# A change to a kernel

A Trainium2 kernel in raw Bass. Each change is traced through the code before it is run; then its result is given, and at the end why.

## The inputs

The reference program's inputs, by name, type and shape:

~~~text
L0_attn_x: float32 [2, 1024, 256]
L0_attn_Wq: float32 [256, 256]
L0_attn_Wk: float32 [64, 256]
L0_attn_Wv: float32 [64, 256]
L0_attn_Wo: float32 [256, 256]
L0_attn_bo: float32 [256]
L0_attn_q_norm_w: float32 [16]
L0_attn_k_norm_w: float32 [16]
L0_ffn_ln_gamma: float32 [256]
L0_ffn_ln_beta: float32 [256]
L0_ffn_spline_bases: float32 [64, 4, 16]
L0_ffn_spline_slopes: float32 [64, 4, 16]
L0_ffn_output_scale: float32 [64]
~~~

## The kernel

This version passes the check below. Parts that the changes do not touch are left out, as marked.

~~~python
from contextlib import ExitStack
import concourse.bass as bass
from concourse import mybir
import numpy as np
P = 128
B, T, C = 2, 1024, 256
NTOK = B * T
NT = NTOK // P
TB = T // P
H, G = 16, 4
D = C // H
R = H // G
HG = H + G
SLOTS = P // D
QKW = (H + G) * D
PROJ = QKW + G * D
VW = 32
SOFT_CAP = 50.0
MASKED = float(np.exp(np.float64(-SOFT_CAP)))
SCORE_SCALE = 1.0 / (np.sqrt(D) * SOFT_CAP)
RMS_EPS = 1e-6
LN_EPS = 1e-5
TILES, SLICE, GRID, CLUSTERS = 64, 4, 16, 8
PER = TILES // CLUSTERS
FG = 4
NF = NT // FG
BIG = 3.0e38
UMAX = float(np.float32(1.0 - 1e-6))
RSQRT_MAGIC = 1597463007.0
PRING = 4
ORING = 4
UNITS = [(s, kb) for s in range(NT) for kb in range(s % TB + 1)]
NU = len(UNITS)
LAST = [max(u for u, (s, _) in enumerate(UNITS) if s == t) for t in range(NT)]
PLAN = {
    -1: [("norm_a", 0, 1), ("tables",), ("norm_a", 1, 3), ("norm_b", 0, 1), ("turn", 0, 1), ("norm_b", 1, 3), ("project", 0),
         ("rope_a", 0, 1), ("turn", 1, 1), ("project", 1), ("rope_b", 0, 1), ("slopes",), ("signs",), ("rope_a", 1, 1),
         ("turn", 2, 2), ("project", 2), ("rope_b", 1, 1)],
    0: [("norm_a", 4, 4), ("project", 3), ("rope_a", 2, 2)],
    1: [("norm_b", 4, 4), ("rope_b", 2, 2), ("turn", 4, 2)],
    2: [("project", 4)],
    3: [("project", 5), ("rope_a", 4, 2), ("rope_b", 4, 2), ("turn", 6, 2)],
    4: [("project", 6)],
    5: [("project", 7), ("rope_a", 6, 2), ("rope_b", 6, 2)],
    7: [("suffix", 0)],
    8: [("norm_a", 8, 4)],
    9: [("norm_b", 8, 4), ("turn", 8, 2)], 10: [("project", 8)], 11: [("project", 9), ("rope_a", 8, 2)],
    12: [("rope_b", 8, 2)],
    13: [("turn", 10, 2)], 14: [("project", 10), ("ffn_a", 0)], 15: [("project", 11), ("rope_a", 10, 2)],
    16: [("rope_b", 10, 2)],
    17: [("ffn_b", 0), ("norm_a", 12, 4)],
    18: [("norm_b", 12, 4), ("turn", 12, 2)], 19: [("project", 12)], 20: [("project", 13), ("rope_a", 12, 2)],
    21: [("rope_b", 12, 2)],
    22: [("turn", 14, 2)], 23: [("project", 14), ("ffn_c", 0)], 24: [("project", 15), ("rope_a", 14, 2)],
    25: [("rope_b", 14, 2)],
    26: [("suffix", 1), ("ffn_d", 0)], 27: [("ffn_a", 1)], 28: [("ffn_e", 0)],
    29: [("ffn_b", 1)], 31: [("ffn_c", 1)], 33: [("ffn_d", 1)], 35: [("ffn_e", 1), ("ffn_a", 2)],
    36: [("ffn_b", 2)], 38: [("ffn_c", 2)], 40: [("ffn_d", 2)], 42: [("ffn_e", 2), ("ffn_a", 3)],
    43: [("ffn_b", 3)], 45: [("ffn_c", 3)], 47: [("ffn_d", 3)], 49: [("ffn_e", 3)],
    50: [("extremes",)], 51: [("extremes_row",)], 52: [("ffn_grid",)],
}
def plan(u, *task):
    PLAN.setdefault(u, []).append(task)
for _f, _u in enumerate((6, 10, 27, 30)):
    plan(_u, "base", _f)
_free = 8
for _s in range(NT):
    _free = max(_free, LAST[_s] + 3)
    if _free + 2 < NU:
        for _k, _name in enumerate(("out_norm", "out_turn", "out_project")):
            plan(_free + _k, _name, _s)
        _free += 2
    else:
        for _name in ("out_norm", "out_turn", "out_project"):
            plan(NU + 1, _name, _s)
for _f, _u in ((3, 53), (0, 56), (1, 59), (2, 62)):
    plan(_u, "pick_turn", _f)
    plan(_u + 1, "pick", _f)
PLAN = {u: PLAN[u] for u in sorted(PLAN)}
TASKS = [t for ts in PLAN.values() for t in ts]
FRONT = ("turn", "project", "suffix")
BACK = ("signs", "out_norm", "out_turn", "out_project", "extremes", "extremes_row", "pick_turn", "pick")
FRONT_USES = [t for t in TASKS if t[0] in FRONT]
BACK_USES = [t for t in TASKS if t[0] in BACK]
STATS = [t for t in TASKS if t[0] in ("norm_a", "ffn_a")]
ROPES = [t for t in TASKS if t[0] == "rope_a"]
MVRING = 4
PICKS = [t[1] for t in TASKS if t[0] == "pick"]
EARLY_F = tuple(f for f in range(NF) if TASKS.index(("pick", f)) < TASKS.index(("out_project", FG * f)))
assert all(f in EARLY_F or TASKS.index(("pick", f)) > TASKS.index(("out_project", FG * f + FG - 1)) for f in range(NF))
V_GAMMA, V_BETA, V_BO, V_KEY, V_GRID = 0, C, 2 * C, 3 * C, 3 * C + TILES
V_ALL = 3 * C + TILES + GRID
def build(nc, x, wproj, wo, vectors, tables, wnorm, grid_rows, ident, out):
    f32, bf16, i32 = mybir.dt.float32, mybir.dt.bfloat16, mybir.dt.int32
    ALU = mybir.AluOpType
    ACT = mybir.ActivationFunctionType
    X = mybir.AxisListType.X
    ctx = ExitStack()
    with ctx:
        def sb(name, shape, dt=f32):
            return ctx.enter_context(nc.sbuf_tensor(name, shape, dt))
        def pb(name, shape, dt=f32):
            return ctx.enter_context(nc.psum_tensor(name, shape, dt))
        def sem(name):
            return ctx.enter_context(nc.semaphore(name))
        xs = sb("xs", [P, NT, C])
        xn = sb("xn", [P, NT, C])
        xf = xn
        xnT = sb("xnT", [P, 2, 2, P])
# ... lines 110 to 112 left out
        tab = sb("tab", [P, TB, 2, 2, D])
        tab_raw = sb("tab_raw", [P, TB, 2, D])
        wn = sb("wn", [P, 2, 2, D])
        rows = sb("rows", [TILES, 2 * SLICE * GRID + 1])
        idn = sb("idn", [P, P])
        masked = sb("masked", [P, P])
        raw = sb("raw", [P, 2, QKW])
        rot = sb("rot", [P, 2, 2, QKW])
        sq = sb("sq", [P, 2, QKW])
        tmp = sb("tmp", [P, 2, QKW])
        parts = sb("parts", [P, 3, 2, QKW], bf16)
        combos = sb("combos", [P, 2, HG, SLOTS, D], bf16)
        qT = sb("qT", [P, TB, H, P], bf16)
        kT = sb("kT", [P, NT, G, P], bf16)
        val = sb("val", [P, NT, G, VW])
        suffix = sb("suffix", [P, B, TB - 1, G, D + 1])
        probs = sb("probs", [P, PRING, H, P])
        oT = sb("oT", [P, ORING, G * P])
        osum = sb("osum", [P, H, D + 1])
        oinv = sb("oinv", [P, H])
        y = sb("y", [P, C])
        yT = sb("yT", [P, 2, P])
        stats = sb("stats", [P, FG, 6])
        mv = sb("mv", [P, MVRING, FG, 2])
        rstd = sb("rstd", [P, MVRING, FG])
        ssq = sb("ssq", [P, 2, 2 * HG])
        rms = sb("rms", [P, 2, 2 * HG])
        newton = sb("newton", [P, 4, 2 * HG])
# ... lines 141 to 169 left out
        front = pb("front", [P, 512])
# ... lines 171 to 177 left out
        xn_ready = sem("xn_ready")
        front_filled, front_read = sem("front_filled"), sem("front_read")
        back_filled, back_read = sem("back_filled"), sem("back_read")
        combos_ready = sem("combos_ready")
        turned = sem("turned")
        scores_ready, tanh_done, exp_done, mask_done, pv_done = (
            sem(n) for n in ("scores_ready", "tanh_done", "exp_done", "mask_done", "pv_done"))
        oacc_read = sem("oacc_read")
        dve_chain = sem("dve_chain")
        pool_chain = sem("pool_chain")
        stats_ready = sem("stats_ready")
        rstd_ready = sem("rstd_ready")
        sq_ready = sem("sq_ready")
        cos_ready = sem("cos_ready")
        ssq_ready = sem("ssq_ready")
        rms_ready = sem("rms_ready")
        normed2 = sem("normed2")
        xf_ready = sem("xf_ready")
        base_ready = sem("base_ready")
        signs_ready = sem("signs_ready")
        signed = sem("signed")
        choice_ready = sem("choice_ready")
        slice_ready = sem("slice_ready")
        lowb_ready = sem("lowb_ready")
        signs_rhs = sem("signs_rhs")
        osum_ready = sem("osum_ready")
        y_ready = sem("y_ready")
        delta_ready = sem("delta_ready")
        delta_added = sem("delta_added")
        out_done = sem("out_done")
        front_use, back_use = FRONT_USES.index, BACK_USES.index
        block = ctx.enter_context(nc.Block())
        @block.sync
        def _(sp):
            sp.dma_start(xs[:, 0:1], x[:, 0:1]).then_inc(x_in[0], 16)
            sp.dma_start(wproj_sb[:], wproj).then_inc(wproj_in, 16)
            sp.dma_start(xs[:, 1:2], x[:, 1:2]).then_inc(x_in[1], 16)
            for i in range(2, len(xchunks)):
                t0, n = xchunks[i]
                sp.dma_start(xs[:, t0:t0 + n], x[:, t0:t0 + n]).then_inc(x_in[i], 16)
            for t in range(NT):
                sp.wait_ge(combos_ready, t + 1)
                if t:
                    sp.wait_ge(turned, 32 * t)
                if t >= TB:
                    sp.wait_ge(scores_ready, LAST[t - TB] + 1)
                sp.dma_start_transpose(qT[:, t % TB], combos[:, t % 2, 0:H].rearrange("p h s d -> p (h s d)"))\
                    .then_inc(turned, 16)
# ... lines 226 to 229 left out
            for f in range(NF):
                if f not in EARLY_F:
                    sp.wait_ge(delta_added, PICKS.index(f) + 1)
                    sp.dma_start(out[:, FG * f:FG * f + FG], xs[:, FG * f:FG * f + FG]).then_inc(out_done, 16)
                    n_out += 1
# ... lines 235 to 241 left out
        def _(pool):
            nc.gpsimd.memset(masked[:], MASKED).then_inc(const_ready, 1)
            nc.gpsimd.memset(ones[:], 1.0).then_inc(const_ready, 1)
            nc.gpsimd.memset(val[:, :, :, D:VW], 0.0).then_inc(pool_chain, 1)
            pool.wait_ge(pool_chain, 1)
            nc.gpsimd.memset(val[:, :, :, D:D + 1], 1.0).then_inc(const_ready, 1)
            chain = [1]
            def link(ins):
                chain[0] += 1
                ins.then_inc(pool_chain, 1)
                pool.wait_ge(pool_chain, chain[0])
            def every(v0):
                return vec[:, v0:v0 + C].rearrange("p (o c) -> p o c", o=1).broadcast_to([P, FG, C])
            POOL = nc.gpsimd
            def rsqrt(v, n):
                g0, a, b = (newton[:, k, 0:n] for k in range(3))
                link(POOL.tensor_scalar(g0.bitcast(i32), v.bitcast(i32), -0.5, RSQRT_MAGIC, ALU.mult, ALU.add))
                for _ in range(3):
                    link(POOL.tensor_tensor(a, v, g0, ALU.mult))
                    link(POOL.tensor_tensor(b, a, g0, ALU.mult))
                    link(POOL.tensor_scalar(b, b, -0.5, 1.5, ALU.mult, ALU.add))
                    link(POOL.tensor_tensor(g0, b, g0, ALU.mult))
                return g0
            def variance(task):
                k, n = STATS.index(task), FG if task[0] == "ffn_a" else task[2]
                pool.wait_ge(stats_ready, k + 1)
                v = newton[:, 3, 0:n]
                link(POOL.tensor_scalar(v, mv[:, k % MVRING, 0:n, 1], LN_EPS, None, ALU.add))
                r = rsqrt(v, n)
                POOL.tensor_copy(rstd[:, k % MVRING, 0:n], r).then_inc(rstd_ready, 1)
            def head_rms(t0, n):
                k, m = ROPES.index(("rope_a", t0, n)), n * HG
                qk = raw[:, t0 % 2:t0 % 2 + n]
                pool.wait_ge(front_read, front_use(("project", t0 + n - 1)) + 1)
                if k:
                    pool.wait_ge(ssq_ready, k)
                POOL.tensor_tensor(sq[:, 0:n], qk, qk, ALU.mult).then_inc(sq_ready, 1)
                if k >= 2:
                    t1, n1 = ROPES[k - 2][1:]
                    pool.wait_ge(combos_ready, t1 + n1)
                if k == 0:
                    pool.wait_ge(tab_ready, 1)
                heads = qk.rearrange("p n (h d) -> p n h d", d=D)
                rv = rot[:, k % 2, 0:n].rearrange("p n (h d) -> p n h d", d=D)
                for i in range(n):
                    for w, (h0, h1) in enumerate(((0, H), (H, HG))):
                        cos = tab[:, t0 % TB + i, 0, w:w + 1, :].broadcast_to([P, h1 - h0, D])
                        last = POOL.tensor_tensor(rv[:, i, h0:h1], heads[:, i, h0:h1], cos, ALU.mult)
                last.then_inc(cos_ready, 1)
                pool.wait_ge(ssq_ready, k + 1)
                mean, r = newton[:, 3, 0:m], rms[:, k % 2, 0:m]
                link(POOL.tensor_scalar(mean, ssq[:, k % 2, 0:m], 1.0 / D, None, ALU.mult))
                g0 = rsqrt(mean, m)
                link(POOL.tensor_tensor(r, mean, g0, ALU.mult))
                POOL.tensor_scalar(r, r, RMS_EPS, None, ALU.add).then_inc(rms_ready, 1)
            for u in range(-1, NU + 2):
                if 1 <= u <= NU and UNITS[u - 1][1] == UNITS[u - 1][0] % TB:
                    pool.wait_ge(exp_done, u)
                    pr = probs[:, (u - 1) % PRING]
                    POOL.affine_select(out=pr, in_=pr, pattern=[[0, H], [1, P]], compare_op=ALU.is_ge,
                                       fill=MASKED, base=0, channel_multiplier=-1).then_inc(mask_done, 1)
                for task in PLAN.get(u, ()):
# ... lines 304 to 310 left out
                    elif kind == "base":
                        if f == 0:
                            pool.wait_ge(vec_in, 16)
                        pool.wait_ge(xn_ready, FG * f + FG)
                        link(POOL.tensor_tensor(xs[:, fs], xs[:, fs], xn[:, fs], ALU.add))
                        POOL.tensor_tensor(xs[:, fs], xs[:, fs], every(V_BO), ALU.add).then_inc(base_ready, 1)
                    elif kind == "ffn_b":
                        pool.wait_ge(normed2, f + 1)
                        link(POOL.tensor_tensor(xf[:, fs], xf[:, fs], every(V_GAMMA), ALU.mult))
                        POOL.tensor_tensor(xf[:, fs], xf[:, fs], every(V_BETA), ALU.add).then_inc(xf_ready, 1)
                    elif kind == "ffn_c":
                        pool.wait_ge(signs_ready, f + 1)
                        slopes = ss[:].rearrange("p (o t) j -> p o (t j)", o=1).broadcast_to([P, FG, C])
                        POOL.tensor_tensor(big[:], big[:], slopes, ALU.mult).then_inc(signed, 1)
                    elif kind == "ffn_d":
                        pool.wait_ge(choice_ready, f + 1)
                        POOL.tensor_tensor(big[:].rearrange("p n (t j) -> p (n t) j", j=SLICE),
                                           xf[:, fs].rearrange("p n (t j) -> p (n t) j", j=SLICE),
                                           chosen[:, fs].rearrange("p n (t o) -> p (n t) o", o=1)
                                           .broadcast_to([P, FG * TILES, SLICE]), ALU.mult).then_inc(slice_ready, 1)
                    elif kind == "out_norm":
                        s = task[1]
                        pool.wait_ge(osum_ready, s + 1)
                        ob = oinv[:].rearrange("p (h o) -> p h o", o=1).broadcast_to([P, H, D])
                        POOL.tensor_tensor(y[:].rearrange("p (h d) -> p h d", d=D), osum[:, :, 0:D], ob, ALU.mult)\
                            .then_inc(y_ready, 1)
                    elif kind == "pick":
                        pool.wait_ge(delta_ready, PICKS.index(f) + 1)
                        for i in range(FG):
                            ob = chosen[:, FG * f + i].rearrange("p (t o) -> p t o", o=1).broadcast_to([P, TILES, SLICE])
                            db = delta[:, i:i + 1].broadcast_to([P, TILES, SLICE])
                            last = POOL.tensor_tensor(big[:, i].rearrange("p (t j) -> p t j", j=SLICE), ob, db, ALU.mult)
                        link(last)
                        if f not in EARLY_F:
                            pool.wait_ge(back_read, back_use(("out_project", FG * f + FG - 1)) + 1)
                        POOL.tensor_tensor(xs[:, fs], xs[:, fs], big[:], ALU.add).then_inc(delta_added, 1)
        @block.scalar
        def _(act):
            act.dma_start(idn[:], ident).then_inc(ident_in, 16)
            act.dma_start(wn[:], wnorm).then_inc(wn_in, 16)
            act.dma_start(tab_raw[:], tables).then_inc(tab_in, 16)
            act.dma_start(vec[:], vectors).then_inc(vec_in, 16)
            act.dma_start(rows[:], grid_rows).then_inc(rows_in, 16)
# ... lines 354 to 364 left out
        def _(pe):
            def take_front(task):
                n = front_use(task)
                if n:
                    pe.wait_ge(front_read, n)
            def take_back(task):
                n = back_use(task)
                if n:
                    pe.wait_ge(back_read, n)
            def score(u):
                s, kb = UNITS[u]
                kt = s - s % TB + kb
                if kb == 0:
                    pe.wait_ge(turned, 32 * (s + 1))
                if u:
                    pe.wait_ge(tanh_done, u)
                for g in range(G):
                    last = nc.tensor.matmul(scores[:, R * g:R * g + R, :], kT[:, kt, g, :],
                                            qT[:, s % TB, R * g:R * g + R, :], start=True, stop=True)
                last.then_inc(scores_ready, 1)
            def value(u):
# ... lines 386 to 392 left out
                if u == 0:
                    pe.wait_ge(const_ready, 3)
                pe.wait_ge(front_read, front_use(("project", kt)) + 1)
                for g in range(G):
                    for r in range(R):
# ... lines 398 to 402 left out
            def do(task):
# ... lines 404 to 445 left out
                elif kind == "out_turn":
                    take_back(task)
                    pe.wait_ge(y_ready, task[1] + 1)
                    for c in range(2):
                        last = nc.tensor.transpose(back[:, P * c:P * c + P], y[:, P * c:P * c + P], idn[:])
# ... lines 451 to 484 left out
        def _(dve):
            chain = [0]
            def link(ins):
                chain[0] += 1
                ins.then_inc(dve_chain, 1)
                dve.wait_ge(dve_chain, chain[0])
            V = nc.vector
            def moments(src, t0, n, k):
                if k >= MVRING:
                    dve.wait_ge(rstd_ready, k - MVRING + 1)
                if k:
                    dve.wait_ge(stats_ready, k)
                for i in range(n):
                    last = V.bn_stats(stats[:, i], src[:, t0 + i])
                link(last)
                for i in range(n):
                    last = V.bn_aggr(mv[:, k % MVRING, i], stats[:, i])
                last.then_inc(stats_ready, 1)
            def center(src, dst, t0, n, k):
                dve.wait_ge(rstd_ready, k + 1)
                for i in range(n):
                    yield V.tensor_scalar(dst[:, t0 + i], src[:, t0 + i], mv[:, k % MVRING, i, 0:1],
                                          rstd[:, k % MVRING, i:i + 1], ALU.subtract, ALU.mult)
            def rope_a(t0, n):
                k, m, half = ROPES.index(("rope_a", t0, n)), n * HG, D // 2
                heads = raw[:, t0 % 2:t0 % 2 + n].rearrange("p n (h d) -> p n h d", d=D)
                tv = tmp[:, 0:n].rearrange("p n (h d) -> p n h d", d=D)
                for i in range(n):
                    for w, (h0, h1) in enumerate(((0, H), (H, HG))):
                        for lo, hi in ((0, half), (half, D)):
                            sin = tab[:, t0 % TB + i, 1, w:w + 1, lo:hi].broadcast_to([P, h1 - h0, half])
                            last = V.tensor_tensor(tv[:, i, h0:h1, lo:hi], heads[:, i, h0:h1, D - hi:D - lo], sin, ALU.mult)
                last.then_inc(dve_chain, 1)
                chain[0] += 1
                dve.wait_ge(sq_ready, k + 1)
                V.tensor_reduce(ssq[:, k % 2, 0:m], sq[:, 0:n].rearrange("p n (h d) -> p (n h) d", d=D), X, ALU.add)\
                    .then_inc(ssq_ready, 1)
                dve.wait_ge(dve_chain, chain[0])
                dve.wait_ge(cos_ready, k + 1)
                link(V.tensor_tensor(rot[:, k % 2, 0:n], rot[:, k % 2, 0:n], tmp[:, 0:n], ALU.add))
            def rope_b(t0, n):
                k, m = ROPES.index(("rope_a", t0, n)), n * HG
                dve.wait_ge(rms_ready, k + 1)
                inv, rr = ssq[:, k % 2, 0:m], rot[:, k % 2, 0:n]
                link(V.reciprocal(inv, rms[:, k % 2, 0:m]))
                rall = rr.rearrange("p n (h d) -> p (n h) d", d=D)
                link(V.tensor_tensor(rall, rall, inv.rearrange("p (h o) -> p h o", o=1).broadcast_to([P, m, D]), ALU.mult))
                p1, p2, p3 = (parts[:, j, 0:n] for j in range(3))
                def lay(j, q_slots, k_slots):
                    for i in range(n):
                        c = combos[:, (t0 + i) % 2]
                        for h0, h1, places in ((0, H, q_slots), (H, HG, k_slots)):
                            count = len(range(SLOTS)[places])
                            v = parts[:, j, i, D * h0:D * h1].rearrange("p (h o d) -> p h o d", o=1, d=D)
                            yield i, V.tensor_copy(c[:, h0:h1, places], v.broadcast_to([P, h1 - h0, count, D]))
                link(V.tensor_copy(p1, rr))
                V.tensor_tensor(rr, rr, p1, ALU.subtract).then_inc(dve_chain, 1)
                chain[0] += 1
                if t0 + n > 2:
                    dve.wait_ge(turned, 32 * (t0 + n - 2))
                for _ in lay(0, slice(0, 3), slice(0, 7, 3)):
                    pass
                dve.wait_ge(dve_chain, chain[0])
                link(V.tensor_copy(p2, rr))
                V.tensor_tensor(p3, rr, p2, ALU.subtract).then_inc(dve_chain, 1)
                chain[0] += 1
                for _ in lay(1, slice(3, 6), slice(1, 8, 3)):
                    pass
                dve.wait_ge(dve_chain, chain[0])
                for j, (i, ins) in enumerate(lay(2, slice(6, 8), slice(2, 6, 3))):
                    if j % 2:
                        ins.then_inc(combos_ready, 1)
            def ffn_choose(f):
                fs = slice(FG * f, FG * f + FG)
                dve.wait_ge(signed, f + 1)
                link(V.tensor_reduce(tsc[:].rearrange("p n t -> p (n t)"), big[:].rearrange("p n (t j) -> p (n t) j", j=SLICE), X, ALU.add))
                link(V.tensor_reduce(csc[:], tsc[:].rearrange("p n (c k) -> p (n c) k", k=PER), X, ALU.add))
                kc = vec[:, V_KEY:V_KEY + TILES].rearrange("p (o t) -> p o t", o=1).broadcast_to([P, FG, TILES])
                link(V.scalar_tensor_tensor(key[:], tsc[:], float(PER), kc, ALU.mult, ALU.add))
                k3 = key[:].rearrange("p n (c k) -> p (n c) k", k=PER)
                cb = csc[:].rearrange("p (c o) -> p c o", o=1).broadcast_to([P, FG * CLUSTERS, PER])
                link(V.scalar_tensor_tensor(k3, cb, float(PER * P), k3, ALU.mult, ALU.add))
                link(V.tensor_reduce(best[:], key[:], X, ALU.max))
                bb = best[:].rearrange("p (n o) -> p n o", o=1).broadcast_to([P, FG, TILES])
                V.tensor_tensor(chosen[:, fs], key[:], bb, ALU.is_equal).then_inc(choice_ready, 1)
            def ffn_extremes(f):
                fs = slice(FG * f, FG * f + FG)
                oh = chosen[:, fs]
                dve.wait_ge(slice_ready, f + 1)
# ... lines 574 to 588 left out
                if f:
                    ins = V.tensor_tensor(low[:], low[:], key[:, 0:2], ALU.min)
                    if f == NF - 1:
                        ins.then_inc(lowb_ready, 1)
                    else:
                        link(ins)
            def do(task):
# ... lines 596 to 600 left out
                if kind == "norm_a":
                    t0, n = task[1:]
                    for i, (c0, cn) in enumerate(xchunks):
                        if c0 < t0 + n and t0 < c0 + cn:
                            dve.wait_ge(x_in[i], 16)
                    moments(xs, t0, n, STATS.index(task))
                elif kind == "norm_b":
                    t0, n = task[1:]
                    for ins in center(xs, xn, t0, n, STATS.index(("norm_a", t0, n))):
                        ins.then_inc(xn_ready, 1)
                elif kind == "turn":
                    n = task[2]
                    V.tensor_copy(xnT[:, task[1] % 2:task[1] % 2 + n].rearrange("p i c t -> p (i c t)"), front[:, 0:C * n]).then_inc(front_read, 1)
                elif kind == "project":
                    t = task[1]
                    if t == 0:
                        dve.wait_ge(const_ready, 3)
                    V.tensor_copy(val[:, t, :, 0:D], front[:, QKW:PROJ].rearrange("p (g d) -> p g d", g=G))
                    V.tensor_copy(raw[:, t % 2], front[:, 0:QKW]).then_inc(front_read, 1)
                    dve.wait_ge(front_read, front_use(task) + 1)
                elif kind == "tables":
                    dve.wait_ge(wn_in, 16)
                    dve.wait_ge(tab_in, 16)
                    for k in range(2):
                        for w in range(2):
                            last = V.tensor_tensor(tab[:, :, k, w], tab_raw[:, :, k], wn[:, k, w:w + 1].broadcast_to([P, TB, D]), ALU.mult)
                    last.then_inc(tab_ready, 1)
                elif kind == "slopes":
                    dve.wait_ge(rows_in, 16)
                    half = SLICE * GRID
                    link(V.tensor_reduce(sgn[:], rows[:, half:2 * half].rearrange("k (j g) -> k j g", g=GRID), X, ALU.add))
                    link(V.tensor_scalar(sgn[:], sgn[:], 1.0 / GRID, None, ALU.mult))
                    link(V.tensor_scalar(sgn_ge[:], sgn[:], 0.0, -1.0, ALU.is_ge, ALU.add))
                    link(V.scalar_tensor_tensor(sgn[:], sgn[:], 0.0, sgn_ge[:], ALU.is_gt, ALU.add))
                    dve.wait_ge(ident_in, 16)
                    V.tensor_tensor(sdiag[:], idn[0:TILES, 0:TILES].rearrange("k (t o) -> k t o", o=1).broadcast_to([TILES, TILES, SLICE]),
                                    sgn[:].rearrange("k (o j) -> k o j", o=1).broadcast_to([TILES, TILES, SLICE]), ALU.mult).then_inc(signs_rhs, 1)
                    link(V.tensor_scalar(rows[:, 0:2 * half], rows[:, 0:2 * half], rows[:, 2 * half:2 * half + 1], None, ALU.mult))
                elif kind == "rope_a":
                    rope_a(*task[1:])
                elif kind == "rope_b":
                    rope_b(*task[1:])
                elif kind == "signs":
                    V.tensor_copy(ss[:].rearrange("p t j -> p (t j)"), back[:, 0:C]).then_inc(back_read, 1)
                elif kind == "suffix":
                    V.tensor_copy(suffix[:, task[1]].rearrange("p q g d -> p (q g d)"),
                                  front[:, 0:(TB - 1) * G * (D + 1)]).then_inc(front_read, 1)
                elif kind == "out_norm":
                    s = task[1]
                    b, qt = divmod(s, TB)
                    acc = back[:].rearrange("p (g r w) -> p g r w", g=G, w=VW)
                    dst = osum[:].rearrange("p (g r) d -> p g r d", g=G)
                    if s:
                        dve.wait_ge(y_ready, s)
                    if qt < TB - 1:
                        if qt == 0:
                            dve.wait_ge(front_read, front_use(("suffix", b)) + 1)
                        sfx = suffix[:, b, qt].rearrange("p g (o d) -> p g o d", o=1).broadcast_to([P, G, R, D + 1])
                        ins = V.tensor_tensor(dst, acc[:, :, :, 0:D + 1], sfx, ALU.add)
                    else:
                        ins = V.tensor_copy(dst, acc[:, :, :, 0:D + 1])
                    ins.then_inc(back_read, 1)
                    dve.wait_ge(back_read, back_use(task) + 1)
                    V.reciprocal(oinv[:], osum[:, :, D]).then_inc(osum_ready, 1)
                elif kind == "out_turn":
                    V.tensor_copy(yT[:].rearrange("p c t -> p (c t)"), back[:, 0:C]).then_inc(back_read, 1)
                elif kind == "out_project":
                    s = task[1]
                    dve.wait_ge(base_ready, s // FG + 1)
                    if s // FG in EARLY_F:
                        dve.wait_ge(delta_added, PICKS.index(s // FG) + 1)
                    V.tensor_tensor(xs[:, s], xs[:, s], back[:, 0:C], ALU.add).then_inc(back_read, 1)
                elif kind == "ffn_a":
                    f = task[1]
                    moments(xn, FG * f, FG, STATS.index(task))
                elif kind == "ffn_b":
                    f = task[1]
                    dve.wait_ge(base_ready, f + 1)
                    tile = next(t for t in FRONT_USES if t[0] == "turn" and t[1] + t[2] == FG * f + FG)
                    dve.wait_ge(front_filled, front_use(tile) + 1)
                    for i, ins in enumerate(center(xn, xf, FG * f, FG, STATS.index(("ffn_a", f)))):
                        if i == FG - 1:
                            ins.then_inc(normed2, 1)
                elif kind == "ffn_c":
                    f = task[1]
                    fs = slice(FG * f, FG * f + FG)
                    dve.wait_ge(xf_ready, f + 1)
                    link(V.tensor_scalar(big[:], xf[:, fs], 0.0, -1.0, ALU.is_ge, ALU.add))
                    V.scalar_tensor_tensor(big[:], xf[:, fs], 0.0, big[:], ALU.is_gt, ALU.add).then_inc(signs_ready, 1)
                elif kind == "ffn_d":
                    ffn_choose(task[1])
                elif kind == "ffn_e":
                    ffn_extremes(task[1])
                elif kind == "extremes":
                    link(V.tensor_reduce(lowc[:], back[:, 0:P], X, ALU.min))
                    V.tensor_scalar(lowb[:], masked[:], 0.0, lowc[:], ALU.mult, ALU.add).then_inc(back_read, 1)
                elif kind == "extremes_row":
                    V.tensor_copy(lowr[:].rearrange("p a t -> p (a t)"), back[:, 0:P]).then_inc(back_read, 1)
# ... lines 699 to 726 left out
                elif kind == "pick":
# ... lines 728 to 730 left out
                    if PICKS.index(f):
                        dve.wait_ge(delta_added, PICKS.index(f))
                    for a in range(2):
                        last = V.tensor_tensor(bprod[:, :, a], back[:].rearrange("p (n a m) -> p n a m", n=FG, a=2)[:, :, a],
# ... lines 735 to 739 left out
                    link(V.tensor_tensor(delta[:], bsel[:, :, 1], u16[:, fs], ALU.mult))
                    V.tensor_tensor(delta[:], delta[:], bsel[:, :, 0], ALU.add).then_inc(delta_ready, 1)
            for u in range(-1, NU + 2):
                if u >= 2 and UNITS[u - 2][1] == UNITS[u - 2][0] % TB:
                    s = UNITS[u - 2][0]
                    dve.wait_ge(pv_done, u - 1)
                    if s >= ORING:
                        dve.wait_ge(back_filled, back_use(("out_norm", s - ORING)) + 1)
                    V.tensor_copy(oT[:, s % ORING], oacc[:, s % 2]).then_inc(oacc_read, 1)
                for task in PLAN.get(u, ()):
                    do(task)
def kernel(**inputs):
# ... lines 752 to 754 left out
    def tiled(w, n):
        return np.ascontiguousarray(w.reshape(n, P, -1).transpose(1, 0, 2))
# ... lines 757 to 764 left out
    tables = np.stack([np.concatenate([cos, cos], 1), np.concatenate([sin, -sin], 1)], 1)
# ... lines 766 to 781 left out
    args = [nc.dram_tensor(k, v.shape, mybir.dt.from_np(v.dtype), kind="ExternalInput").ap() for k, v in arrays.items()]
    out = nc.dram_tensor("out", (P, NT, C), mybir.dt.float32, kind="ExternalOutput").ap()
# ... lines 784 to 788 left out
~~~

## The check

Each version is built for the chip and then run in the instruction-level simulator with its race detector on. The run must end, and the outputs must be finite and agree with the reference within bounds. A version can fail by a data race, a semaphore race, a deadlock, NaN or inf, wrong values, a read of memory that it has not written, or a refusal by the build. The simulator fills memory that was never written with NaN and refuses most reads of bytes that still belong to an earlier tile.

## Change 1, to the kernel above

~~~diff
--- before.py
+++ after.py
@@ -33,39 +33,37 @@
 NU = len(UNITS)
 LAST = [max(u for u, (s, _) in enumerate(UNITS) if s == t) for t in range(NT)]
 PLAN = {
-    -1: [("norm_a", 0, 1), ("tables",), ("norm_a", 1, 3), ("norm_b", 0, 1), ("turn", 0, 1), ("norm_b", 1, 3), ("project", 0),
-         ("rope_a", 0, 1), ("turn", 1, 1), ("project", 1), ("rope_b", 0, 1), ("slopes",), ("signs",), ("rope_a", 1, 1),
-         ("turn", 2, 2), ("project", 2), ("rope_b", 1, 1)],
-    0: [("norm_a", 4, 4), ("project", 3), ("rope_a", 2, 2)],
-    1: [("norm_b", 4, 4), ("rope_b", 2, 2), ("turn", 4, 2)],
-    2: [("project", 4)],
-    3: [("project", 5), ("rope_a", 4, 2), ("rope_b", 4, 2), ("turn", 6, 2)],
-    4: [("project", 6)],
-    5: [("project", 7), ("rope_a", 6, 2), ("rope_b", 6, 2)],
-    7: [("suffix", 0)],
-    8: [("norm_a", 8, 4)],
-    9: [("norm_b", 8, 4), ("turn", 8, 2)], 10: [("project", 8)], 11: [("project", 9), ("rope_a", 8, 2)],
-    12: [("rope_b", 8, 2)],
-    13: [("turn", 10, 2)], 14: [("project", 10), ("ffn_a", 0)], 15: [("project", 11), ("rope_a", 10, 2)],
-    16: [("rope_b", 10, 2)],
-    17: [("ffn_b", 0), ("norm_a", 12, 4)],
-    18: [("norm_b", 12, 4), ("turn", 12, 2)], 19: [("project", 12)], 20: [("project", 13), ("rope_a", 12, 2)],
-    21: [("rope_b", 12, 2)],
-    22: [("turn", 14, 2)], 23: [("project", 14), ("ffn_c", 0)], 24: [("project", 15), ("rope_a", 14, 2)],
-    25: [("rope_b", 14, 2)],
-    26: [("suffix", 1), ("ffn_d", 0)], 27: [("ffn_a", 1)], 28: [("ffn_e", 0)],
-    29: [("ffn_b", 1)], 31: [("ffn_c", 1)], 33: [("ffn_d", 1)], 35: [("ffn_e", 1), ("ffn_a", 2)],
-    36: [("ffn_b", 2)], 38: [("ffn_c", 2)], 40: [("ffn_d", 2)], 42: [("ffn_e", 2), ("ffn_a", 3)],
-    43: [("ffn_b", 3)], 45: [("ffn_c", 3)], 47: [("ffn_d", 3)], 49: [("ffn_e", 3)],
-    50: [("extremes",)], 51: [("extremes_row",)], 52: [("ffn_grid",)],
+    -1: [("norm_a", 0, 2), ("tables",), ("norm_b", 0, 2), ("turn", 0, 2), ("project", 0), ("project", 1),
+         ("rope_a", 0, 2), ("norm_a", 2, 2), ("slopes",), ("rope_b", 0, 2), ("norm_b", 2, 2), ("turn", 2, 2), ("rope_c", 0, 2),
+         ("signs",)],
+    0: [("project", 2), ("norm_a", 4, 4)],
+    1: [("project", 3), ("rope_a", 2, 2), ("norm_b", 4, 4), ("rope_b", 2, 2)],
+    2: [("rope_c", 2, 2), ("turn", 4, 2)],
+    3: [("project", 4)],
+    4: [("project", 5), ("rope_a", 4, 2)],
+    6: [("rope_b", 4, 2)],
+    7: [("rope_c", 4, 2)],
+    8: [("turn", 6, 2)], 9: [("project", 6)], 10: [("project", 7), ("rope_a", 6, 2)],
+    11: [("suffix", 0), ("norm_a", 8, 4)], 12: [("rope_b", 6, 2)], 13: [("rope_c", 6, 2)],
+    14: [("norm_b", 8, 4), ("turn", 8, 2)], 15: [("project", 8)], 16: [("project", 9), ("rope_a", 8, 2)],
+    17: [("turn", 10, 2)], 18: [("project", 10)], 19: [("rope_b", 8, 2), ("project", 11)], 20: [("rope_c", 8, 2)],
+    21: [("rope_a", 10, 2), ("norm_a", 12, 4)], 23: [("norm_b", 12, 4)], 24: [("rope_b", 10, 2)], 25: [("rope_c", 10, 2)],
+    26: [("turn", 12, 2)], 27: [("project", 12)], 28: [("project", 13), ("rope_a", 12, 2)],
+    29: [("turn", 14, 2)], 30: [("project", 14)], 31: [("rope_b", 12, 2), ("project", 15)], 32: [("rope_c", 12, 2)],
+    33: [("suffix", 1), ("rope_a", 14, 2)], 34: [("ffn_a", 0)], 36: [("rope_b", 14, 2)], 37: [("rope_c", 14, 2)],
+    38: [("ffn_b", 0), ("ffn_a", 1)], 40: [("ffn_c", 0)], 41: [("ffn_d", 0), ("ffn_b", 1)], 42: [("ffn_e", 0), ("ffn_a", 2)],
+    44: [("ffn_c", 1)], 45: [("ffn_d", 1), ("ffn_b", 2)], 46: [("ffn_e", 1), ("ffn_a", 3)],
+    48: [("ffn_c", 2)], 49: [("ffn_d", 2), ("ffn_b", 3)], 50: [("ffn_e", 2)],
+    52: [("ffn_c", 3)], 53: [("ffn_d", 3)], 54: [("ffn_e", 3)],
+    55: [("extremes",)], 56: [("extremes_row",)], 57: [("ffn_grid",)],
 }
 def plan(u, *task):
     PLAN.setdefault(u, []).append(task)
-for _f, _u in enumerate((6, 10, 27, 30)):
+for _f, _u in enumerate((12, 20, 28, 35)):
     plan(_u, "base", _f)
-_free = 8
+_free = 12
 for _s in range(NT):
-    _free = max(_free, LAST[_s] + 3)
+    _free = max(_free, LAST[_s] + 3, 62 if _s == NT - FG else 0)
     if _free + 2 < NU:
         for _k, _name in enumerate(("out_norm", "out_turn", "out_project")):
             plan(_free + _k, _name, _s)
@@ -73,7 +71,7 @@
     else:
         for _name in ("out_norm", "out_turn", "out_project"):
             plan(NU + 1, _name, _s)
-for _f, _u in ((3, 53), (0, 56), (1, 59), (2, 62)):
+for _f, _u in ((3, 60), (0, 63), (1, 65), (2, 67)):
     plan(_u, "pick_turn", _f)
     plan(_u + 1, "pick", _f)
 PLAN = {u: PLAN[u] for u in sorted(PLAN)}
@@ -119,7 +117,7 @@
         raw = sb("raw", [P, 2, QKW])
         rot = sb("rot", [P, 2, 2, QKW])
         sq = sb("sq", [P, 2, QKW])
-        tmp = sb("tmp", [P, 2, QKW])
+        tmp = sb("tmp", [P, 2, 2, QKW])
         parts = sb("parts", [P, 3, 2, QKW], bf16)
         combos = sb("combos", [P, 2, HG, SLOTS, D], bf16)
         qT = sb("qT", [P, TB, H, P], bf16)
@@ -188,6 +186,7 @@
         stats_ready = sem("stats_ready")
         rstd_ready = sem("rstd_ready")
         sq_ready = sem("sq_ready")
+        sin_ready = sem("sin_ready")
         cos_ready = sem("cos_ready")
         ssq_ready = sem("ssq_ready")
         rms_ready = sem("rms_ready")
@@ -200,7 +199,6 @@
         slice_ready = sem("slice_ready")
         lowb_ready = sem("lowb_ready")
         signs_rhs = sem("signs_rhs")
-        osum_ready = sem("osum_ready")
         y_ready = sem("y_ready")
         delta_ready = sem("delta_ready")
         delta_added = sem("delta_added")
@@ -328,12 +326,6 @@
                                            xf[:, fs].rearrange("p n (t j) -> p (n t) j", j=SLICE),
                                            chosen[:, fs].rearrange("p n (t o) -> p (n t) o", o=1)
                                            .broadcast_to([P, FG * TILES, SLICE]), ALU.mult).then_inc(slice_ready, 1)
-                    elif kind == "out_norm":
-                        s = task[1]
-                        pool.wait_ge(osum_ready, s + 1)
-                        ob = oinv[:].rearrange("p (h o) -> p h o", o=1).broadcast_to([P, H, D])
-                        POOL.tensor_tensor(y[:].rearrange("p (h d) -> p h d", d=D), osum[:, :, 0:D], ob, ALU.mult)\
-                            .then_inc(y_ready, 1)
                     elif kind == "pick":
                         pool.wait_ge(delta_ready, PICKS.index(f) + 1)
                         for i in range(FG):
@@ -508,52 +500,53 @@
             def rope_a(t0, n):
                 k, m, half = ROPES.index(("rope_a", t0, n)), n * HG, D // 2
                 heads = raw[:, t0 % 2:t0 % 2 + n].rearrange("p n (h d) -> p n h d", d=D)
-                tv = tmp[:, 0:n].rearrange("p n (h d) -> p n h d", d=D)
+                tv = tmp[:, k % 2, 0:n].rearrange("p n (h d) -> p n h d", d=D)
                 for i in range(n):
                     for w, (h0, h1) in enumerate(((0, H), (H, HG))):
                         for lo, hi in ((0, half), (half, D)):
                             sin = tab[:, t0 % TB + i, 1, w:w + 1, lo:hi].broadcast_to([P, h1 - h0, half])
                             last = V.tensor_tensor(tv[:, i, h0:h1, lo:hi], heads[:, i, h0:h1, D - hi:D - lo], sin, ALU.mult)
-                last.then_inc(dve_chain, 1)
-                chain[0] += 1
+                last.then_inc(sin_ready, 1)
                 dve.wait_ge(sq_ready, k + 1)
                 V.tensor_reduce(ssq[:, k % 2, 0:m], sq[:, 0:n].rearrange("p n (h d) -> p (n h) d", d=D), X, ALU.add)\
                     .then_inc(ssq_ready, 1)
-                dve.wait_ge(dve_chain, chain[0])
-                dve.wait_ge(cos_ready, k + 1)
-                link(V.tensor_tensor(rot[:, k % 2, 0:n], rot[:, k % 2, 0:n], tmp[:, 0:n], ALU.add))
+            def lay(t0, n, j, q_slots, k_slots, done=None):
+                for i in range(n):
+                    c = combos[:, (t0 + i) % 2]
+                    for h0, h1, places in ((0, H, q_slots), (H, HG, k_slots)):
+                        count = len(range(SLOTS)[places])
+                        v = parts[:, j, i, D * h0:D * h1].rearrange("p (h o d) -> p h o d", o=1, d=D)
+                        last = V.tensor_copy(c[:, h0:h1, places], v.broadcast_to([P, h1 - h0, count, D]))
+                    if done is not None:
+                        last.then_inc(done, 1)
             def rope_b(t0, n):
                 k, m = ROPES.index(("rope_a", t0, n)), n * HG
+                dve.wait_ge(sin_ready, k + 1)
+                dve.wait_ge(cos_ready, k + 1)
+                V.tensor_tensor(rot[:, k % 2, 0:n], rot[:, k % 2, 0:n], tmp[:, k % 2, 0:n], ALU.add).then_inc(dve_chain, 1)
+                chain[0] += 1
                 dve.wait_ge(rms_ready, k + 1)
                 inv, rr = ssq[:, k % 2, 0:m], rot[:, k % 2, 0:n]
                 link(V.reciprocal(inv, rms[:, k % 2, 0:m]))
                 rall = rr.rearrange("p n (h d) -> p (n h) d", d=D)
                 link(V.tensor_tensor(rall, rall, inv.rearrange("p (h o) -> p h o", o=1).broadcast_to([P, m, D]), ALU.mult))
-                p1, p2, p3 = (parts[:, j, 0:n] for j in range(3))
-                def lay(j, q_slots, k_slots):
-                    for i in range(n):
-                        c = combos[:, (t0 + i) % 2]
-                        for h0, h1, places in ((0, H, q_slots), (H, HG, k_slots)):
-                            count = len(range(SLOTS)[places])
-                            v = parts[:, j, i, D * h0:D * h1].rearrange("p (h o d) -> p h o d", o=1, d=D)
-                            yield i, V.tensor_copy(c[:, h0:h1, places], v.broadcast_to([P, h1 - h0, count, D]))
+                p1 = parts[:, 0, 0:n]
                 link(V.tensor_copy(p1, rr))
                 V.tensor_tensor(rr, rr, p1, ALU.subtract).then_inc(dve_chain, 1)
                 chain[0] += 1
                 if t0 + n > 2:
                     dve.wait_ge(turned, 32 * (t0 + n - 2))
-                for _ in lay(0, slice(0, 3), slice(0, 7, 3)):
-                    pass
+                lay(t0, n, 0, slice(0, 3), slice(0, 7, 3))
+            def rope_c(t0, n):
+                k = ROPES.index(("rope_a", t0, n))
+                rr, p2, p3 = rot[:, k % 2, 0:n], parts[:, 1, 0:n], parts[:, 2, 0:n]
                 dve.wait_ge(dve_chain, chain[0])
                 link(V.tensor_copy(p2, rr))
                 V.tensor_tensor(p3, rr, p2, ALU.subtract).then_inc(dve_chain, 1)
                 chain[0] += 1
-                for _ in lay(1, slice(3, 6), slice(1, 8, 3)):
-                    pass
+                lay(t0, n, 1, slice(3, 6), slice(1, 8, 3))
                 dve.wait_ge(dve_chain, chain[0])
-                for j, (i, ins) in enumerate(lay(2, slice(6, 8), slice(2, 6, 3))):
-                    if j % 2:
-                        ins.then_inc(combos_ready, 1)
+                lay(t0, n, 2, slice(6, 8), slice(2, 6, 3), combos_ready)
             def ffn_choose(f):
                 fs = slice(FG * f, FG * f + FG)
                 dve.wait_ge(signed, f + 1)
@@ -640,6 +633,8 @@
                     rope_a(*task[1:])
                 elif kind == "rope_b":
                     rope_b(*task[1:])
+                elif kind == "rope_c":
+                    rope_c(*task[1:])
                 elif kind == "signs":
                     V.tensor_copy(ss[:].rearrange("p t j -> p (t j)"), back[:, 0:C]).then_inc(back_read, 1)
                 elif kind == "suffix":
@@ -661,7 +656,9 @@
                         ins = V.tensor_copy(dst, acc[:, :, :, 0:D + 1])
                     ins.then_inc(back_read, 1)
                     dve.wait_ge(back_read, back_use(task) + 1)
-                    V.reciprocal(oinv[:], osum[:, :, D]).then_inc(osum_ready, 1)
+                    link(V.reciprocal(oinv[:], osum[:, :, D]))
+                    ob = oinv[:].rearrange("p (h o) -> p h o", o=1).broadcast_to([P, H, D])
+                    V.tensor_tensor(y[:].rearrange("p (h d) -> p h d", d=D), osum[:, :, 0:D], ob, ALU.mult).then_inc(y_ready, 1)
                 elif kind == "out_turn":
                     V.tensor_copy(yT[:].rearrange("p c t -> p (c t)"), back[:, 0:C]).then_inc(back_read, 1)
                 elif kind == "out_project":
~~~

### Trace

1. Hunks in order.
- `PLAN`: new task order, two-tile `norm_a`/`rope_a`, a new task `rope_c`, and later `ffn_*`. It touches the order on Pool, PE and DVE.
- `base`, `_free` and pick positions: 12/20/28/35, a start of 12, a clamp of 62 for tile 12, and picks at 60/63/65/67.
- `tmp` gains a two-deep ring.
- `sin_ready` is added and `osum_ready` removed.
- Pool `out_norm` is removed. The `y` product moves to DVE, over `oinv`, `osum`, `y`.
- `rope_a` loses its `cos_ready` wait and its add. `rope_b` gets both. `rope_c` takes the second half, over `rot`, `parts`, `combos`.
- `do` dispatches `rope_c`.

2. Space: `tmp` grows by 2·320·4 = 2560 bytes per partition. The full total cannot be formed because some allocations are left out. The growth is small.

3. Does the `y` product on DVE lose an order? `link(V.reciprocal(oinv...))` waits for the reciprocal. `osum` was completed at `dve.wait_ge(back_read, back_use(task) + 1)`. The next overwrite of `y` comes after an `out_turn` on DVE, which copies `back` once the PE has filled it from `y`; the fill wait itself is in left-out lines. Two SBUF inputs, both 128 partitions from partition 0, are legal. `osum_ready` has no printed user left. Closed by the `link`, as far as printed.

4. Does `rope_c` read settled data? The last chain increment in `rope_b` is on `V.tensor_tensor(rr, rr, p1, ...).then_inc(dve_chain, 1)`, with `chain[0] += 1`. `rope_c` opens with `dve.wait_ge(dve_chain, chain[0])`. Links between them only raise the count, so the wait still covers it. `p3` is awaited before its `lay`. `combos_ready` rises once per tile, at the last copy of that tile. The add in `rope_b` increments the chain, and `link(V.reciprocal...)` then waits for a count that includes it. Closed.

5. Are the rings of two safe? `ROPES` is 0,2,4,...,14 by tile, k = 0..7. Every `rope_a` of k+1 stands after `rope_c` of k: `rope_a 10` at 21 after `rope_c 8` at 20, and `rope_a 14` at 33 after `rope_c 12` at 32. So `tmp[k % 2]`, `ssq` and `rms` hold. `rot[k % 2]` is rewritten by Pool only after `pool.wait_ge(combos_ready, t1 + n1)`. `sq` is guarded by `ssq_ready, k`.

6. Do scores deadlock? `LAST` is 0,2,5,9,14,20,27,35,36,38,41,45,50,56,63,71 and NU is 72. Tile 2 scores at u=3, with `rope_c 2` at DVE u=2. Tile 4 scores at u=10, with `rope_c 4` at 7. Tile 6 scores at u=21, with its `rope_c` at 13. Tile 14 starts at u=57, with its `rope_c` at 37. The transpose for tile 8 waits on LAST[0], and tile 15 on LAST[7]+1 = 36. `rope_b 14` at 36 needs tiles up to 13, thus score 20. No cycle appears.

7. Out schedule: `out_norm` runs at 12, 14, ..., 24 for tiles 0 to 6, then 38, 40, 42, 44, 48, 62, 64, 66, with tile 15 at 73. `oT` for tile 4 at u=16 needs `out_norm 0`, at 12. `pick 3` at 61 precedes `out_project 12` at 64, so f=3 stays early. Picks 0, 1, 2 at 64, 66, 68 follow `out_project 11` at 50. The assert holds. `suffix 0` at 11 precedes `out_norm 0`.

8. `raw` has two slots, `raw[:, t % 2]`. Its readers are DVE `rope_a` and Pool `head_rms`, which reads `qk` for `sq` and then `heads` for the `cos` products. Its writer is DVE `project`: `V.tensor_copy(raw[:, t % 2], front[:, 0:QKW])`. What keeps `project(t0+2)` behind Pool's reads? Formerly `rope_a` itself waited `dve.wait_ge(cos_ready, k + 1)`. Now `rope_a` waits only `sq_ready`, which Pool raises before the `cos` products begin. The `cos_ready` wait sits in `rope_b`.
 So any `project` between `rope_a` and `rope_b` is suspect.
- k=0: both ropes in -1, `project 2` at 0: closed.
- k=1: both in 1, `project 4` at 3: closed.
- k=2: 4 and 6, `project 6` at 9: closed.
- k=3: 10 and 12, `project 8` at 15: closed.
- k=4: `rope_a 8` at 16, `project 10` at 18, `rope_b 8` at 19. Open. `project 11` in 19 comes after `rope_b`.
- k=5: 21 and 24, `project 12` at 27: closed.
- k=6: `rope_a 12` at 28, `project 14` at 30, `rope_b 12` at 31. Open.

9. Does another path order k=4? Tile 8 lies in `raw[:, 0]` and tile 10 overwrites `raw[:, 0]`. Pool at u=16 does `sq`, increments, then issues two `cos` products for i=0 and two for i=1, with `cos_ready` on the last. DVE after `sq_ready` reduces `sq`, then runs `out_norm 2` and `out_project 1` in u=16, `turn 10` and `out_turn 2` in 17, then `project 10`. Their printed waits are on PE fills, on DVE's own `y_ready`, `back_read` and `dve_chain`, and on `base_ready` 1 (Pool u=12, before the products).
 Could the PE carry the order through a mask? Pool selects at u with u-1 in `LAST`: u=15, then u=21. A mask that follows the products is thus the one for unit 20, too late for PE work up to u=18. `rstd_ready` for norm_a 8 came from u=11. `rms_ready` is first awaited in `rope_b`.
 The PE body of `project` and DVE lines 596-600 are left out, but they are unchanged by this diff, and formerly needed no such wait.

10. The same test for k=6: `head_rms(12)` on Pool at u=28 follows the mask for unit 27 in that same trip, and the next mask is at 36. `base 2` at 28 is appended after the rope, but DVE first needs `base_ready` 3 at `out_project 8` (u=42). `project 14` at 30 is again unordered with the `cos` reads of `raw[:, 0]`. The Trainium skill's overview page says the engines run in parallel and meet only through semaphores, so a likely lead in time is no order.

11. Weighing: the `y`, chain, ring and schedule suspicions closed. The open fault is DVE's write of `raw[:, 0]` in `project 10`, against Pool's `cos` read of tile 8, repeated for tiles 14 and 12. No printed wait orders it on any schedule; if the timing went badly it would also give wrong values, but the race detector should meet the pair first. The forecast is a data race on `raw`, with some doubt left by unseen PE lines.

Verdict before the run: it fails with a data race (chance of passing: 11 in 100).

### Result

The version failed with a data race.

~~~text
RaceCondition: Single-core race (core 0)
WRITE(raw) without proper synchronization with prior op READ(raw) which is Pool instruction #162, but this WRITE is only synchronized with Pool instructions through #161.
Prior Instruction I-475 :  PL TensorTensor wait:S[combos_ready]>=6 out=[dt.float32@rot_set:[[1280, 128], [1, 256]]] in=[dt.float32@raw_set:[[640, 128], [1, 256]], dt.float32@tab_set:[[512, 128], [0, 16], [1, 16]]] op=AluOpType.mult 
Current Instruction I-3722 : DVE TensorCopy out=[dt.float32@raw_set:[[640, 128], [1, 320]]] in=[dt.float32@front_set:[[512, 128], [1, 320]]]  update:S[front_read]++1
~~~

## Trying a fix

Steps 8 and 9 found this. Pool #162 is the first `cos` product of tile 8 (`combos_ready` >= 6), and I-3722 is `project 10` writing `raw[:, 0]`. A `cos_ready` wait at that write also covers `project 14` and keeps the later rope add.

~~~diff
--- before.py
+++ after.py
@@ -610,4 +610,6 @@
                         dve.wait_ge(const_ready, 3)
                     V.tensor_copy(val[:, t, :, 0:D], front[:, QKW:PROJ].rearrange("p (g d) -> p g d", g=G))
+                    if t >= 2:
+                        dve.wait_ge(cos_ready, 1 + next(i for i, r in enumerate(ROPES) if r[1] <= t - 2 < r[1] + r[2]))
                     V.tensor_copy(raw[:, t % 2], front[:, 0:QKW]).then_inc(front_read, 1)
                     dve.wait_ge(front_read, front_use(task) + 1)
~~~

`project 10` now waits for count 5 and `project 14` for count 7, each raised after the last `cos` read of the tiles in the slots. Pool needs only earlier DVE work for these, so no cycle appears. The next increment of `cos_ready` needs a later `front_read`, so it follows the wait. No space changes. The remaining risk is a second fault in the new schedule or on left-out lines, which the first stop would have hidden. Chance of passing: 82 in 100.

The patched version passed the check.

The patched version passed, so the wait closes the reported race and no later fault stopped the check; it was not run on a chip. It cures the fault. It gives up copying `project 10` or `project 14` into `raw` during the `cos` products. The same hunk covers `project 14`, which no run tested alone. "Pool needs only earlier DVE work" is false: `pool.wait_ge(exp_done, u)` needs other engines too.

## Why change 1 failed

In the passing kernel `rope_a` waited `dve.wait_ge(cos_ready, k + 1)`, so every later `project` followed Pool's reads of `raw`. The rule comes from the code and the overview page of the Trainium skill: engines run in parallel and synchronize only through semaphores. Nothing orders the read on a chip either, so tile 8 could take tile 10's values. How often that would happen was not measured.

The trace in hindsight. The forecast before the run was right. Step 8 decided it by listing each `project` between `rope_a` and `rope_b`, and step 9 named the reported pair. Step 7 is false where it has "12, 14, ..., 24 for tiles 0 to 6"; `LAST[_s] + 3` puts tile 5 at 23 and tile 6 at 30. The race does not depend on them. Step 9 is false in a detail: it counts waits on PE fills among the printed waits of the DVE tasks from `out_norm 2` to `project 10`, but the printed code of those tasks has none. Steps 3 and 9 rested partly on left-out PE and DVE lines; the result settles step 9's doubt, since no hidden wait orders this pair. The second fault, tile 14 over tile 12, recounts as real but was not reported. The patched version closes it: `project 14` waits for `cos_ready` 7.

To carry over. When a task is split and a wait moves into its later half, list every task planned between the halves and check whether one overwrites a buffer whose other-engine reader only that wait covered; an earlier signal such as `sq_ready` does not cover reads issued after it.
